# Ordering of the vector engine's early edge-weight passes, and placement of the scalar engine's count-block conversions relative to window output work

A Trainium2 kernel in raw Bass, reviewed for correctness before it was run.

## The reference

~~~python
import numpy as np
import jax
import jax.numpy as jnp
def _softmax(x, axis=-1):
    return jax.nn.softmax(x, axis=axis)
def _gelu(x):
    return jax.nn.gelu(x, approximate=True)
def _silu(x):
    return jax.nn.silu(x)
def _sigmoid(x):
    return jax.nn.sigmoid(x)
def _layernorm(x, axis=-1, eps=1e-05):
    m = jnp.mean(x, axis=axis, keepdims=True)
    v = jnp.var(x, axis=axis, keepdims=True)
    return (x - m) / jnp.sqrt(v + eps)
def _scatter_add(tgt, idx, src, axis=0):
    return tgt.at[idx].add(src)
def _segment_sum(src, seg, n):
    return jax.ops.segment_sum(src, seg, n)
kernel_name = 'mk_gnn_resnorm_d2_gnn_r16_66db2a'
def setup_inputs(seed: int=0):
    np.random.seed(seed)
    _w = jnp.asarray
    def _rec_inputs():
        import jax
        import jax.numpy as jnp
        _gk = jax.random.key(seed)
        x = -0.0003713 + 1 * jax.random.normal(jax.random.fold_in(_gk, 1), (3125, 256), jnp.float32)
        src = jax.random.randint(jax.random.fold_in(_gk, 2), (100000,), 0, 3125, jnp.int32)
        dst = jnp.minimum((3125 * jax.random.uniform(jax.random.fold_in(_gk, 3), (100000,)) ** 2.0).astype(jnp.int32), 49999)
        _o = jnp.argsort(dst, stable=True)
        src = src[_o]
        dst = dst[_o]
        edge_type_4 = jax.random.randint(jax.random.fold_in(_gk, 12), (100000,), 0, 4, jnp.int32)
        return (x, src, dst, edge_type_4)
    x, src, dst, edge_type_4 = _rec_inputs()
    def _L0_gnn_setup():
        import jax, jax.numpy as jnp
        import numpy as np
        N_NODES = 3125
        key = jax.random.key(seed)
        k1, k2, k3 = jax.random.split(key, 3)
        x = jax.random.normal(k1, (N_NODES, 256), dtype=jnp.float32)
        W = jax.random.normal(k2, (256, 256), dtype=jnp.float32) * (1.0 / np.sqrt(256))
        edge_index = jax.random.randint(k3, (2, 100000), 0, N_NODES, dtype=jnp.int64)
        return {'x': x, 'W': W, 'edge_index': edge_index}
    _L0_gnn_all = _L0_gnn_setup()
    _L0_gnn_in = {k: v for k, v in _L0_gnn_all.items() if k in ('W',)}
    del _L0_gnn_all
    def _L1_gnn_setup():
        import jax, jax.numpy as jnp
        import numpy as np
        N_NODES = 3125
        N_EDGES = 50000
        DIM = 256
        DEPTH = 4
        N_REL = 4
        EPS = 1e-05
        def _rgcn_layer(X, W, root, bias, gamma, beta, src, dst, etype, inv_deg):
            h = jnp.einsum('ni,rio->rno', X, W)
            msg = h[etype, src] * inv_deg[:, None]
            agg = jax.ops.segment_sum(msg, dst, num_segments=X.shape[0])
            out = agg + X @ root + bias
            mu = jnp.mean(out, axis=-1, keepdims=True)
            var = jnp.mean(jnp.square(out - mu), axis=-1, keepdims=True)
            out = (out - mu) * jax.lax.rsqrt(var + EPS) * gamma + beta
            out = jax.nn.elu(out)
            return out + X
        key = jax.random.key(seed)
        ks = jax.random.split(key, 8)
        scale = 1.0 / np.sqrt(DIM)
        return {'node_embedding': jax.random.normal(ks[0], (N_NODES, DIM), jnp.float32), 'weights': jax.random.normal(ks[1], (DEPTH, N_REL, DIM, DIM), jnp.float32) * scale, 'roots': jax.random.normal(ks[2], (DEPTH, DIM, DIM), jnp.float32) * scale, 'biases': jax.random.normal(ks[3], (DEPTH, DIM), jnp.float32) * 0.01, 'ln_gamma': jnp.ones((DEPTH, DIM), jnp.float32), 'ln_beta': jnp.zeros((DEPTH, DIM), jnp.float32), 'edge_index': jax.random.randint(ks[4], (2, N_EDGES), 0, N_NODES, jnp.int32), 'edge_type': jax.random.randint(ks[5], (N_EDGES,), 0, N_REL, jnp.int32)}
    _L1_gnn_all = _L1_gnn_setup()
    _L1_gnn_in = {k: v for k, v in _L1_gnn_all.items() if k in ('weights', 'roots', 'biases', 'ln_gamma', 'ln_beta')}
    del _L1_gnn_all
    return {'x': x, 'src': src, 'dst': dst, 'edge_type_4': edge_type_4, 'L0_gnn_W': _L0_gnn_in['W'], 'L1_gnn_weights': _L1_gnn_in['weights'], 'L1_gnn_roots': _L1_gnn_in['roots'], 'L1_gnn_biases': _L1_gnn_in['biases'], 'L1_gnn_ln_gamma': _L1_gnn_in['ln_gamma'], 'L1_gnn_ln_beta': _L1_gnn_in['ln_beta']}
def reference(x, src, dst, edge_type_4, L0_gnn_W, L1_gnn_weights, L1_gnn_roots, L1_gnn_biases, L1_gnn_ln_gamma, L1_gnn_ln_beta):
    import jax
    import jax.numpy as jnp
    def _L0_gnn_ref(x, W, edge_index):
        import jax, jax.numpy as jnp
        import numpy as np
        N_NODES = 3125
        N = x.shape[0]
        src, dst = (edge_index[0], edge_index[1])
        h = x @ W
        deg = jax.ops.segment_sum(jnp.ones_like(dst, dtype=h.dtype), dst, num_segments=N)
        deg_inv_sqrt = jnp.where(deg > 0, jax.lax.rsqrt(jnp.maximum(deg, 1)), 0.0)
        norm = deg_inv_sqrt[src] * deg_inv_sqrt[dst]
        msgs = h[src] * norm[:, None]
        out = jax.ops.segment_sum(msgs, dst, num_segments=N)
        return out
    def _L1_gnn_ref(node_embedding, weights, roots, biases, ln_gamma, ln_beta, edge_index, edge_type):
        import jax, jax.numpy as jnp
        import numpy as np
        N_NODES = 3125
        N_EDGES = 50000
        DIM = 256
        DEPTH = 4
        N_REL = 4
        EPS = 1e-05
        def _rgcn_layer(X, W, root, bias, gamma, beta, src, dst, etype, inv_deg):
            h = jnp.einsum('ni,rio->rno', X, W)
            msg = h[etype, src] * inv_deg[:, None]
            agg = jax.ops.segment_sum(msg, dst, num_segments=X.shape[0])
            out = agg + X @ root + bias
            mu = jnp.mean(out, axis=-1, keepdims=True)
            var = jnp.mean(jnp.square(out - mu), axis=-1, keepdims=True)
            out = (out - mu) * jax.lax.rsqrt(var + EPS) * gamma + beta
            out = jax.nn.elu(out)
            return out + X
        src, dst = (edge_index[0], edge_index[1])
        cnt = jnp.zeros((node_embedding.shape[0], N_REL), node_embedding.dtype)
        cnt = cnt.at[dst, edge_type].add(1.0)
        inv_deg = 1.0 / jnp.maximum(cnt[dst, edge_type], 1.0)
        X = node_embedding
        for l in range(DEPTH):
            X = _rgcn_layer(X, weights[l], roots[l], biases[l], ln_gamma[l], ln_beta[l], src, dst, edge_type, inv_deg)
        return X
    edge_index = jnp.stack([src, dst])
    x = _layernorm(x + _L0_gnn_ref(x, L0_gnn_W, edge_index), axis=-1)
    x = _layernorm(x + _L1_gnn_ref(x, L1_gnn_weights, L1_gnn_roots, L1_gnn_biases, L1_gnn_ln_gamma, L1_gnn_ln_beta, edge_index, edge_type_4), axis=-1)
    return x
_drawn_inputs = setup_inputs
def setup_inputs(seed=0):
    import zlib
    import numpy as np
    out = dict(_drawn_inputs(seed))
    spreads = {'L1_gnn_ln_gamma': (1.0, 0.2), 'L1_gnn_ln_beta': (0.0, 0.1)}
    factors = {'L1_gnn_biases': 8.0}
    for name, (base, spread) in spreads.items():
        noise = np.random.default_rng([zlib.crc32(name.encode()), seed]).standard_normal(out[name].shape)
        drawn = base * np.exp(spread * noise) if base else spread * noise
        out[name] = jnp.asarray(drawn.astype(out[name].dtype))
    for name, factor in factors.items():
        out[name] = (out[name] * factor).astype(out[name].dtype)
    return out
~~~

## The kernel before

This version failed with a data race:

~~~text
RaceCondition: Single-core race (core 0)
WRITE(found) without proper synchronization with prior op WRITE(found) which is DVE instruction #1284, but this WRITE is only synchronized with DVE instructions through #1275.
Prior Instruction I-59309 : DVE TensorScalarPtr out=[dt.float16@found_set:[[512, 128], [1, 512]], dt.float32@weight_set:[[618, 128], [1, 1]]] in=[dt.float32@iota_set:[[512, 128], [1, 512]], dt.float32@key_set:[[618, 128], [1, 1]], dt.float32@arena_set:R[DVE_tmp_59314][[19200, 128], [3200, 4], [1, 128]]] op0=AluOpType.is_equal reverse0=False op1=AluOpType.mult reverse1=False apply_transpose=False is_tensor_scalar_addr=False is_scalar_tensor_tensor=True is_tensor_tensor_scan=False negate_second_output=False 
Current Instruction I-59319 : DVE TensorScalarPtr out=[dt.float16@found_set:[[512, 128], [1, 512]], dt.float32@weight_set+2:[[618, 128], [1, 1]]] in=[dt.float32@iota_set:[[512, 128], [1, 512]], dt.float32@key_set+2:[[618, 128], [1, 1]], dt.float32@arena_set:R[DVE_tmp_59324][[19200, 128], [3200, 4], [1, 128]]] op0=AluOpType.is_equal reverse0=False op1=AluOpType.mult reverse1=False apply_transpose=False is_tensor_scalar_addr=False is_scalar_tensor_tensor=True is_tensor_tensor_scan=False negate_second_output=False 
~~~

Parts that the change does not touch are left out, as marked.

~~~python
import concourse.bass as bass
from concourse import mybir
from contextlib import ExitStack
def build_program(nc, x, src, dst, etype, w0, weights, roots, biases, gammas, betas, out,
                  h0_table, h_tables, inv_dram, x1_dram, placed_dram):
    f32, f16, i32 = mybir.dt.float32, mybir.dt.float16, mybir.dt.int32
    i16 = mybir.dt.int16
    ALU = mybir.AluOpType
    ACT = mybir.ActivationFunctionType
    AXX = mybir.AxisListType.X
    N, D = x.shape
    E = src.shape[0]
    L, R = weights.shape[0], weights.shape[1]
    P = 128
    NW = -(-N // P)
    TAIL = N - (NW - 1) * P
    NPAD = NW * P
    KT = D // P
    EP = 125
    EC = E // EP
    assert EP * EC == E
    KH, H = 3, 2
    K = KH * H
    NDE = E * K // NW
    NT = (E - NDE + NW * (P - 1)) // P
    DT = (NDE + NW * H * (P - 1)) // P
    DT += (NT + DT) % 2
    NTA = NT + DT
    NB = NW * (1 + H)
    ND = NW * H
    HALF = 8
    BODY = 2 * HALF
    MSGS = 16
    RING = MSGS + 4
    WINS = 8
    AW = KH * R * P
    AF = 3
    OH = 4
    FEW = 4
    DA = 5
    NOWHERE = 2 * AW
    done_at = [(j + 1) * NT // NW for j in range(NW)]
    NPS = 4
    SB = 8
    SU = 2 * SB
    SM = 5
    SS = SB - SM
    SR = 2 * SM
    HB = NTA // 2
    WB = NT // 2
    assert HB * 2 == NTA and WB * 2 == NT and HB <= 512 and EC % SU == 0
    CW = 5
    NC = NW // CW
    SLOT = (0, 1, 0, 1, 2)
    CD = CW * D
    EPS = 1e-5
    LOWBITS = 9
    LOW = 1 << LOWBITS
    placed_dram = nc.dram_tensor("placed_rows", (P * NTA, 2), f32, kind="Internal").ap()
    count_dram = nc.dram_tensor("count_blocks", (ND, P, AW), i16, kind="Internal").ap()
    ctx = ExitStack()
    with ctx:
        def sb(name, shape, dt=f32):
            return ctx.enter_context(nc.sbuf_tensor(name, shape, dt))
        def sem(name):
            return ctx.enter_context(nc.semaphore(name))
# ... lines 67 to 79 left out
        X = sb("X", [P, NW * D])
# ... lines 81 to 87 left out
        EM = 32
# ... lines 89 to 94 left out
        zeros16 = sb("zeros16", [P, R * P], f16)
        d_key = sb("d_key", [P, DT])
        d_slot = sb("d_slot", [P, DT])
        end_i = sb("end_i", [1, ND], i32)
        top_i = sb("top_i", [1, K], i32)
# ... lines 100 to 118 left out
        assert K <= len(hcache0)
        sets_i = hout[0:1, 1, D:D + 2 * DT].bitcast(i32)
        after_i = hout[0:1, 1, D + 2 * DT:D + 3 * DT].bitcast(i32)
        edges_i = hout[0:1, 3, D:D + 2 * DT].bitcast(i32)
        is_new = hout[0:1, 3, D + 2 * DT:D + 3 * DT].bitcast(i32)
        set_i, step_i, open_i, shut_i = (v.rearrange("p (t v) -> p t v", v=2)[:, :, k]
                                         for v in (sets_i, edges_i) for k in range(2))
        assert D + 3 * DT <= R * D
        slots = [msg[:, k, :] for k in range(MSGS)] + [hout[:, CW - 1, k * D:(k + 1) * D]
                                                       for k in range(RING - MSGS)]
        y_win, e_win, x_win = (hout[:, 3, k * D:(k + 1) * D] for k in range(3))
        at = [0]
        def tmp(cols, dt=f32):
            a = arena[0:EP, at[0]:at[0] + cols]
            at[0] += cols
            return a if dt is f32 else a.bitcast(dt)
        src_i, dst_i, typ_i = tmp(EC, i32), tmp(EC, i32), tmp(EC, i32)
        t1_i, t2_i = tmp(EC, i32), tmp(EC, i32)
# ... lines 137 to 140 left out
        EX = EC + SB
# ... lines 142 to 161 left out
        placed = flat[:, 0:2 * NTA].rearrange("p (t v) -> p t v", v=2)
        assert 2 * NTA + NT + DT <= EM * P
        win_ge = flat[0:NW, 2 * NTA:2 * NTA + NT]
        begun_ge = flat[0:ND, 2 * NTA + NT:2 * NTA + NT + DT]
        a_i, b_i, c_i, e_i = (msg[:, 4 * k:4 * k + 4, :].rearrange("p a b -> p (a b)")[:, 0:NTA]
                              .bitcast(i32) for k in range(4))
        pairs = [flat[:, k * (P * R + P * KH) // 2:(k + 1) * (P * R + P * KH) // 2].bitcast(f16)
                 for k in range(OH)]
        key_hot = [v[:, 0:P * R] for v in pairs]
        src_hot = [v[:, P * R:P * R + P * KH] for v in pairs]
        assert OH * (P * R + P * KH) // 2 <= BODY * P
        spare = [D]
        def small(p, cols, dt=f32):
            a = hout[0:p, 0, spare[0]:spare[0] + cols]
            spare[0] += cols
            assert spare[0] <= R * D
            return a if dt is f32 else a.bitcast(dt)
        tot = sb("tot", [P, NB])
        tot_s = sb("tot_s", [P, NW])
# ... lines 181 to 209 left out
        psum = ctx.enter_context(nc.psum_tensor("psum", [P, 8 * 512], f32))
# ... lines 211 to 246 left out
        s_hw = [sem(f"s_hw{j}") for j in range(CW)]
        s_msg = [sem(f"s_msg{k}") for k in range(RING)]
        s_em = sem("s_em")
        s_mm = sem("s_mm")
        s_acc = sem("s_acc")
        s_min = sem("s_min")
        s_exp = sem("s_exp")
        s_apart = sem("s_apart")
        s_h0 = sem("s_h0")
        s_lane = sem("s_lane")
        s_ab = sem("s_ab")
        s_sq = sem("s_sq")
        s_first = sem("s_first")
        s_nmr = sem("s_nmr")
        s_x1w = sem("s_x1w")
        s_x1 = sem("s_x1")
        s_step = sem("s_step")
        s_var = sem("s_var")
        s_wsd = sem("s_wsd")
        s_xn = sem("s_xn")
        s_xc = sem("s_xc")
        s_tw = sem("s_tw")
        s_xe = sem("s_xe")
        s_hm = sem("s_hm")
        s_half = sem("s_half")
        s_half_out = sem("s_half_out")
        s_ev = sem("s_ev")
        s_hs = sem("s_hs")
        s_fin = sem("s_fin")
        s_fsd = sem("s_fsd")
        s_rank = sem("s_rank")
        s_wcol = sem("s_wcol")
        s_wmm = sem("s_wmm")
        s_clear = sem("s_clear")
        s_cleared = sem("s_cleared")
        s_rows = sem("s_rows")
        s_scat = [sem(f"s_scat{b}") for b in range(2)]
        s_back = sem("s_back")
        s_win = sem("s_win")
        s_decoded = sem("s_decoded")
        s_oh = sem("s_oh")
        s_built = sem("s_built")
        s_free = sem("s_free")
        s_stored = [sem(f"s_stored{h}") for h in range(H)]
        s_counts = [sem(f"s_counts{h}") for h in range(H)]
        s_conv = sem("s_conv")
        s_used = sem("s_used")
        s_hc = sem("s_hc")
        s_dstep = sem("s_dstep")
        s_dense = sem("s_dense")
        s_outn = sem("s_outn")
        s_out = sem("s_out")
        MM0 = BODY
        ACC0 = NPS
        BUF = 2
        SORT0 = SU
        ONE0 = 1
        NFIRST, NSTEP, NFIN = 3, 5, 5
        block = ctx.enter_context(nc.Block())
        def cols(tensor, start, n):
            return tensor[:, bass.ds(start, n)]
        def window_at(eng, j):
            return nc.values_load_multi_w_load_instructions(
                order_i[0:1, bass.ds(j, 1)], engines=[eng], min_val=0, max_val=NW - 1,
                skip_runtime_bounds_check_because="a window's number is below NW")[1][0]
        def window_at_tile(t):
            return nc.values_load_multi_w_load_instructions(
                win_i[0:1, t:t + 1], engines=[mybir.EngineType.DVE], min_val=0, max_val=NW - 1,
                skip_runtime_bounds_check_because="a tile's window is below NW")[1][0]
        def dense_tile(j, i):
            d = done_at[j - 1] if j else 0
            return d + 1 + i * 16 // (K * R) if j else 14 + i * 7 // (K * R)
        def put(work, t, step):
            work.setdefault(t, []).append(step)
        def run(work, t):
            for step in work.get(t, ()):
                step()
        def apart(eng):
            eng.sem_inc(s_apart, 1)
        @block.sync
        def _(sp):
            for lst, at_ in ((src, src_i), (dst, dst_i), (etype, typ_i)):
                sp.dma_start(at_, lst.rearrange("(p t) -> p t", p=EP)).then_inc(s_edges, 16)
            xv = X[:, :].rearrange("p (w d) -> p w d", w=NW)
            sp.dma_start(xv[:, 0:NW - 1, :],
                         x[0:(NW - 1) * P, :].rearrange("(w p) d -> p w d", p=P)).then_inc(s_x, 16)
            sp.wait_ge(s_xpad, 1)
# ... lines 334 to 373 left out
            def load_cache(q):
                for i in range(K):
                    c = nc.values_load_multi_w_load_instructions(
                        top_i[0:1, i:i + 1], engines=[mybir.EngineType.SP], min_val=0,
                        max_val=NW - 1,
                        skip_runtime_bounds_check_because="a chunk's number is below NW")[1][0]
                    if q == 0:
                        sp.dma_start(hcache0[i], h0_view[bass.ds(c, 1), :, :]
                                     .rearrange("w p o -> (w p) o")).then_inc(s_hc, 16)
                    else:
                        sp.dma_start(hcache[:, i, :, :], h_views[q % 2][bass.ds(c, 1), :, :, :]
                                     .rearrange("w p r o -> (w p) r o")).then_inc(s_hc, 16)
# ... lines 386 to 424 left out
        def _(pool):
# ... lines 426 to 455 left out
            def gather(q, table, rows):
                if q == 0:
                    pool.wait_ge(s_decoded, 1)
                    for j in range(CW):
                        pool.wait_ge(s_hw[j], 16 * NC)
                else:
                    pool.wait_ge(s_hs, (q * NW + ONE0) * 16)
                for t in range(NT):
# ... lines 464 to 474 left out
        def _(pe):
            pe.wait_ge(s_const, 1)
            pe.sem_inc(s_hmm, BUF)
            def transpose_window(w):
                c, j = divmod(w, CW)
                pe.wait_ge(s_xt, w + (BUF if j == 0 else BUF - 1))
                for k in range(KT):
                    tp = pe.transpose(xt_ps[j % 2][:, k * P:(k + 1) * P],
# ... lines 483 to 545 left out
            def window_work(q, work):
                first = 15 if q else 11
                for j in range(NW):
                    n, at0 = q * NW + j, done_at[j] + first
                    put(work, at0, lambda n=n: window_transposed(q, n))
                    for i in range(2 * KT):
                        h, k = divmod(i, KT)
                        put(work, NT if j == NW - 2 else at0 + 4 + i,
                            lambda n=n, h=h, k=k: window_product(q, n, h, k))
                    for k in range(KT):
                        put(work, NT if j == NW - 2 else at0 + 7 + 2 * KT + k,
                            lambda n=n, k=k: window_root(q, n, k))
            def dense_product(q, j, i):
# ... lines 559 to 566 left out
                if q:
                    to, first = dense_ps[r // 2][:, r % 2 * D:(r % 2 + 1) * D], r % 2 == 0
                    last = r % 2 == 1
                    rows = hcache[:, c, r, :]
                else:
                    to, first, rows = dense_ps[0][:, 0:D], r == 0, hcache0[c]
                    last = r == R - 1
# ... lines 574 to 577 left out
            def aggregate(q):
# ... lines 579 to 583 left out
                for j in range(NW):
                    for i in range(K * R):
                        put(work, dense_tile(j, i), lambda j=j, i=i: dense_product(q, j, i))
                for t in range(NT):
                    n = q * NT + t
# ... lines 589 to 592 left out
                    pe.matmul(agg_ps[n % NPS][:, 0:D], emat[:, n % BODY, :], slots[n % RING],
                              start=True, stop=True).then_inc(s_mm, 1)
                for late in sorted(work):
                    if late >= NT:
                        run(work, late)
            first_products()
            pe.wait_ge(s_wcol, 1)
            for half in range(2):
                pe.matmul(banks[6 + half][0:1, 0:WB], order_col[:, :],
                          win_ge[:, half * WB:(half + 1) * WB], start=True, stop=True)
            pe.matmul(misc_ps[0:1, 0:DT], ones[0:ND, 0:1], begun_ge, start=True, stop=True
                      ).then_inc(s_wmm, 1)
            pe.wait_ge(s_hev, BUF + NW)
# ... lines 606 to 632 left out
            def begin_set(at):
                return pe.matmul(cols(psum, at, R * P), zeros16[:, 0:P], zeros16[:, :],
                                 start=True, stop=False)
            def end_set(at):
                return pe.matmul(cols(psum, at, 1), zeros16[:, 0:P], zeros16[:, 0:1],
                                 start=False, stop=True)
            def bank_at(first, step, c):
                return nc.s_assert_within(first + step * c if c else first, 0, NOWHERE,
                                          skip_runtime_bounds_check_because="its set or NOWHERE")
            def build_counts():
                begin_set(NOWHERE)
                for c in range(KH):
                    begin_set(c * R * P)
                for t in range(DT):
                    k = t % FEW
                    if k == 0:
                        part = slice(t, min(DT, t + FEW))
                        both = slice(2 * t, 2 * min(DT, t + FEW))
                        _, after = nc.values_load_multi_w_load_instructions(
                            after_i[0:1, part], engines=[mybir.EngineType.PE], min_val=1,
# ... lines 653 to 671 left out
                    for c in range(KH):
                        pe.matmul(cols(psum, at + c * R * P if c else at, R * P),
                                  src_hot[t % OH][:, c * P:(c + 1) * P], key_hot[t % OH],
                                  start=False, stop=False)
                end_set(NOWHERE)
# ... lines 677 to 684 left out
        def _(act):
# ... lines 686 to 697 left out
            def copy_chunk(c, last=False):
                for j in range(CW):
                    if not (last and j == CW - 1):
                        copy_transpose(c, j + 1)
                    act.wait_ge(s_hmm, c * CW + (BUF + j + 1))
# ... lines 703 to 729 left out
                act.wait_ge(s_hm, n + 1)
                act.copy(cols(acc, v * D, D), root_ps[:, 0:D]).then_inc(s_ev, 1)
            def final_sd(j):
                act.wait_ge(s_fin, j * NFIN + 4)
                act.activation(wsd[:, :], wmv[:, 1:2], ACT.Sqrt, bias=eps_col[:, :]
                               ).then_inc(s_fsd, 1)
            def load_counts(n, h):
                act.dma_start(counts[:, h, :], count_dram[n % NW * H + h, :, :]
                              ).then_inc(s_counts[h], 16)
            def convert(n, c):
                m, (h, k) = n * K + c, divmod(c, KH)
                if k == 0:
                    act.wait_ge(s_counts[h], (n + 1) * 16)
                if m >= AF:
                    act.wait_ge(s_used, m - AF + 1)
                act.copy(blocks[m % AF], counts[:, h, k * R * P:(k + 1) * R * P]
                         ).then_inc(s_conv, 1)
                if k == KH - 1 and n + 1 < (L + 1) * NW:
                    act.wait_ge(s_conv, m + 1)
                    load_counts(n + 1, h)
            def flush_counts():
                for b in range(ND):
                    if b % WINS == 0:
                        _, ends = nc.values_load_multi_w_load_instructions(
                            end_i[0:1, b:min(ND, b + WINS)],
                            engines=[mybir.EngineType.Activation], min_val=1, max_val=DT)
                    if b < ND - 1:
                        act.wait_ge(s_built, ends[b % WINS])
                    else:
                        act.wait_ge(s_built, DT)
                    if b >= H:
                        act.wait_ge(s_stored[b % H], b // H * 16)
                    for k in range(KH):
                        bank = banks[b % 2 * KH + k]
                        c = act.copy(counts[:, b % H, k * R * P:(k + 1) * R * P], bank)
                    c.then_inc(s_free, 1)
                    act.wait_ge(s_free, b + 3)
                    act.dma_start(count_dram[b, :, :], counts[:, b % H, :]
                                  ).then_inc(s_stored[b % H], 16)
                for h in range(H):
                    act.wait_ge(s_stored[h], NW * 16)
                for h in range(H):
                    load_counts(0, h)
            def window_out(n, v):
                for h in range(2):
                    window_half_out(n, h)
                window_root_out(n, v)
            def serve_messages(q, last=False):
                u = None
                for c in range(K):
                    convert(q * NW, c)
                for j in range(NW):
                    n = q * NW + j
                    v = window_at(mybir.EngineType.Activation, j)
                    if j + 1 < NW:
                        for c in range(AF):
                            convert(n + 1, c)
                    window_sd(n)
                    if j + 1 < NW:
                        for c in range(AF, K - 1):
                            convert(n + 1, c)
                    window_exp(n - NW)
                    if j + 1 < NW:
                        convert(n + 1, K - 1)
                    if last:
                        final_sd(j)
                    else:
                        if j == NW - 1:
                            window_out(n - 1, u)
                        u = v
                        window_features(n, v)
                        window_transposed(n)
                        if j != NW - 2:
                            window_out(n, v)
            def serve_first():
                number = {}
                def normalised(j):
                    number[j] = window_at(mybir.EngineType.Activation, j)
                    first_norm(j)
                    window_features(j, number[j])
                work = {}
                for j in range(NW):
                    at0 = done_at[j] + BODY
                    put(work, at0 + 3, lambda j=j: window_sd(j))
                    put(work, at0 + 8, lambda j=j: normalised(j))
                    put(work, at0 + 12, lambda j=j: window_transposed(j))
                    for h in range(2):
                        put(work, NT + BODY + 4 if j == NW - 2 else at0 + 18 + 2 * h,
                            lambda j=j, h=h: window_half_out(j, h))
                    put(work, NT + BODY + 4 if j == NW - 2 else at0 + 25,
                        lambda j=j: window_root_out(j, number[j]))
                for j in range(NW):
                    for c in range(K):
                        if c < AF:
                            t = dense_tile(j, 0)
                        elif j:
                            t = done_at[j - 1] + BODY + (4, 5, 9)[c - AF]
                        else:
                            t = dense_tile(j, (c - AF) * R + R - 1) + 3
                        put(work, t, lambda j=j, c=c: convert(j, c))
                for t0 in range(0, NT, HALF):
                    tiles = range(t0, min(NT, t0 + HALF))
                    if t0:
                        act.wait_ge(s_em, t0)
                    for i, t in enumerate(tiles):
                        a = act.activation(square[:, i * P:(i + 1) * P], iota[:, 0:P],
                                           ACT.Square, bias=neg_node[:, t:t + 1])
                    a.then_inc(s_sq, 1)
                    act.wait_ge(s_sq, t0 // HALF + 1)
                    for i, t in enumerate(tiles):
                        run(work, t)
                        if t >= BODY:
                            act.wait_ge(s_mm, MM0 + t + 1 - BODY)
                        act.activation(emat[:, t % BODY, :], square[:, i * P:(i + 1) * P],
                                       ACT.Relu, bias=ones[:, 0:1], scale=-1.0).then_inc(s_em, 1)
                for late in sorted(work):
                    if late >= NT:
                        run(work, late)
            copy_transpose(0, 0)
            with act.Fori(0, NC - 1) as c:
                copy_chunk(c)
            copy_chunk(NC - 1, last=True)
            act.wait_ge(s_lane, 1)
            def edge_values(i, again):
                for b in range(2):
                    if again:
                        act.wait_ge(s_scat[b], i * (16 * SS))
                    act.copy(idx[0:EP, b * SS:(b + 1) * SS],
                             row[:, bass.ds(i * SU + (b * SB + SM), SS)])
                    act.copy(leaving[:, b * SS:(b + 1) * SS, :],
                             record[:, bass.ds(i * SU + (b * SB + SM), SS), :]
                             ).then_inc(s_rows, 1)
                    act.wait_ge(s_lane, i * 2 + (b + 2))
                    for m in range(SM):
                        k, n = b * SB + m, b * SM + m
                        act.wait_ge(s_sort_mm, i * SU + (SORT0 + k + 1 - SU))
                        for slot, val in ((slot_a, val_a), (slot_b, val_b)):
                            a = act.activation(slot[:, n, :], lane_hot[:, b, m, :], ACT.Copy,
# ... lines 868 to 893 left out
        def _(dve):
# ... lines 895 to 999 left out
            done(dve.tensor_reduce(d_col[:, :], d_pick[:, :], AXX, ALU.add))
            done(dve.tensor_scalar(begun_ge, iota16[0:ND, 0:DT], d_col[:, :], None, ALU.is_ge))
            done(dve.tensor_tensor(pair_b, by_window(place[:, :]), over_windows(iota[:, 0:NW]),
                                   ALU.is_equal))
# ... lines 1004 to 1022 left out
            def hit_row(w, slot):
                return dve.tensor_scalar(hits[slot], d_hi, iota[0:EP, bass.ds(w, 1)], None,
                                         ALU.is_equal)
            dve.sem_inc(s_rank, 1)
# ... lines 1027 to 1050 left out
            for half in range(2):
                dve.tensor_copy(win_i[:, half * WB:(half + 1) * WB],
                                banks[6 + half][0:1, 0:WB])
            done(dve.tensor_copy(after_i, misc_ps[0:1, 0:DT]))
            done(dve.memset(is_new[:, 0:1], 0))
            done(dve.tensor_tensor(is_new[:, 1:DT], after_i[:, 1:DT], after_i[:, 0:DT - 1],
                                   ALU.subtract))
            done(dve.tensor_scalar(step_i, after_i, 1, None, ALU.bitwise_and))
# ... lines 1059 to 1068 left out
            def spread(v, t, n, s=SB):
                return (v[:, bass.ds(t, s)].rearrange("p (s n) -> p s n", n=1)
                        .to_broadcast([EP, s, n]))
            def lanes(n, s=SB):
                return (iota16[0:EP, 0:n].rearrange("p (s n) -> p s n", s=1)
                        .to_broadcast([EP, s, n]))
            def lane_part(b, t):
# ... lines 1076 to 1109 left out
            dve.scalar_tensor_tensor(dis[:, :], deg[:, :], 0.0, deg_s[:, :],
                                     ALU.is_gt, ALU.mult).then_inc(s_dis, 1)
            dve.wait_ge(s_inv_t, 1)
            dve.tensor_copy(inv_t[:, :], inv_ps[0:R * NW, 0:P]).then_inc(s_inv_s, 1)
            dve.wait_ge(s_back, 16)
            for b in range(2):
                half = slice(b * HB, (b + 1) * HB)
                dve.tensor_tensor(a_i[:, half], sa_ps[b][:, 0:HB], placed[:, half, 0], ALU.add)
                done(dve.scalar_tensor_tensor(b_i[:, half], sb_ps[b][:, 0:HB], -1.0,
                                              placed[:, half, 1], ALU.add, ALU.add))
            done(dve.tensor_scalar(c_i, b_i, 0, None, ALU.max))
            done(dve.tensor_scalar(c_i, c_i, 7, LOWBITS, ALU.bitwise_and,
                                   ALU.logical_shift_left))
            done(dve.tensor_scalar(e_i, a_i, 2, None, ALU.arith_shift_right))
            done(dve.tensor_tensor(c_i, e_i, c_i, ALU.bitwise_or))
            done(dve.tensor_scalar(b_i, b_i, 3, None, ALU.arith_shift_right))
            done(dve.tensor_scalar(a_i, a_i, 3, None, ALU.bitwise_and))
            done(dve.tensor_copy(node[:, :], b_i[:, 0:NT]))
            done(dve.tensor_scalar(neg_node[:, :], node[:, :], -1.0, None, ALU.mult))
            done(dve.tensor_copy(g_src[:, :], c_i[:, 0:NT]))
            dve.scalar_tensor_tensor(g_rel[:, :], a_i[:, 0:NT], float(NPAD), g_src[:, :],
                                     ALU.mult, ALU.add)
            done(dve.scalar_tensor_tensor(key[:, :], a_i[:, 0:NT], float(P), node[:, :],
                                          ALU.mult, ALU.add))
            a_d, b_d, c_d, e_d = (v[:, NT:NTA] for v in (a_i, b_i, c_i, e_i))
            done(dve.scalar_tensor_tensor(d_key[:, :], a_d, float(P), b_d, ALU.mult, ALU.add))
            done(dve.tensor_scalar(e_d, c_d, P - 1, None, ALU.bitwise_and))
            done(dve.tensor_copy(d_slot[:, :], e_d))
            done(dve.tensor_scalar(c_d, c_d, 7, None, ALU.arith_shift_right))
            chunk, part = e_d.bitcast(f32), a_d.bitcast(f32)
            done(dve.tensor_copy(chunk, c_d))
            for i in range(K):
                if i % KH:
                    done(dve.tensor_scalar(part, chunk, top[:, i:i + 1], float(i % KH * P),
                                           ALU.is_equal, ALU.mult))
                    done(dve.tensor_tensor(d_slot[:, :], d_slot[:, :], part, ALU.add))
            dve.sem_inc(s_decoded, 1)
            dve.wait_ge(s_decoded, 1)
            dve.wait_ge(s_h0, NW)
            dve.memset(acc, 0.0).then_inc(s_acc, ACC0)
            inv_v = inv_b.rearrange("p (r w d) -> p r w d", r=R, w=NW)
            key_v = iota[:, :].rearrange("p (r d) -> p r d", r=R)
            def edge_weights(t, w):
                dve.scalar_tensor_tensor(
                    found[:, :, :], key_v, key[:, t:t + 1],
                    inv_v[:, :, bass.ds(w, 1), :].rearrange("p r w d -> p r (w d)"),
                    ALU.is_equal, ALU.mult, accum_out=weight[:, t:t + 1])
            early = [t * NT // DT for t in range(DT)]
            for t in range(DT):
                if t >= OH:
                    dve.wait_ge(s_built, t - OH + 1)
                dve.tensor_scalar(src_hot[t % OH], iota16[:, 0:KH * P], d_slot[:, t:t + 1], None,
                                  ALU.is_equal)
                dve.tensor_scalar(key_hot[t % OH], iota16[:, 0:R * P], d_key[:, t:t + 1], None,
                                  ALU.is_equal).then_inc(s_oh, 1)
                if t == OH:
                    dve.wait_ge(s_inv_b, 16)
                    for late in range(OH):
                        edge_weights(early[late], window_at_tile(early[late]))
                if t >= OH:
                    edge_weights(early[t], window_at_tile(early[t]))
            def edge_matrix(q, t):
                n = q * NT + t
                dve.tensor_scalar(emat[:, n % BODY, :], iota[:, 0:P], node[:, t:t + 1],
                                  weight[:, t:t + 1], ALU.is_equal, ALU.mult).then_inc(s_em, 1)
            def add_tiles(q, work):
                for t in range(NT):
                    n = q * NT + t
                    if t % WINS == 0:
                        _, wins = nc.values_load_multi_w_load_instructions(
                            win_i[0:1, t:min(NT, t + WINS)],
                            engines=[mybir.EngineType.DVE], min_val=0, max_val=NW - 1,
                            skip_runtime_bounds_check_because="a tile's window is below NW")
                    w = wins[t % WINS]
                    dve.wait_ge(s_acc, ACC0 + n)
                    if q == 0:
                        if t not in early:
                            edge_weights(t, w)
                    elif t + HALF < NT:
                        edge_matrix(q, t + HALF)
                    dve.wait_ge(s_mm, MM0 + n + 1)
                    a = cols(acc, w * D, D)
                    dve.tensor_tensor(a, a, agg_ps[n % NPS][:, 0:D], ALU.add).then_inc(s_acc, 1)
                    if t + 1 in work:
                        work[t + 1]()
                for at in sorted(work):
                    if at > NT:
                        work[at]()
            def first_work(n, v):
                def after(i):
                    dve.wait_ge(s_first, n * NFIRST + i)
                def scaled():
                    dve.wait_ge(s_acc, ACC0 + done_at[n])
                    dve.wait_ge(s_xc, n + ONE0)
                    dve.scalar_tensor_tensor(y_win, cols(acc, v * D, D), cols(dis, v, 1),
                                             cols(X, v * D, D), ALU.mult, ALU.add
                                             ).then_inc(s_first, 1)
                def partial():
                    after(1)
                    dve.bn_stats(wstats[:, :], y_win).then_inc(s_first, 1)
                def variance():
                    after(2)
                    apart(dve)
                    dve.bn_aggr(wmv[:, :], wstats[:, :]).then_inc(s_var, 1)
                def inverse():
                    dve.wait_ge(s_wsd, n + 1)
                    dve.reciprocal(wrstd[:, :], wsd[:, :]).then_inc(s_first, 1)
                    after(3)
                    dve.wait_ge(s_var, n + 1)
                    dve.scalar_tensor_tensor(wnmr[:, :], wmv[:, 0:1], -1.0, wrstd[:, :],
                                             ALU.mult, ALU.mult).then_inc(s_nmr, 1)
                return {0: scaled, 1: partial, 2: variance, 6: inverse}
            def window_work(q, j, v):
                m = (q - 1) * NW + j
                n = q * NW + j
                a, x_old = cols(acc, v * D, D), cols(X, v * D, D)
                mean_, var_in = wmv[:, 0:1], wstats[:, :]
                def step(ins):
                    ins.then_inc(s_step, 1)
                def after(i):
                    dve.wait_ge(s_step, m * NSTEP + i)
                def partial():
                    dve.wait_ge(s_acc, ACC0 + q * NT + done_at[j])
                    step(dve.bn_stats(var_in, a))
                def variance():
# ... lines 1235 to 1263 left out
                if q < L:
                    return work
                def own(i):
                    dve.wait_ge(s_fin, j * NFIN + i)
# ... lines 1268 to 1288 left out
                work.update({11: sum_of_layers, 13: final_variance, 16: final_inverse,
                             17: final_norm})
                return work
            def dense_added(q, j):
                n, v = q * NW + j, window_at(mybir.EngineType.DVE, j)
                a = cols(acc, v * D, D)
                dve.wait_ge(s_used, (n + 1) * K)
                dve.wait_ge(s_acc, ACC0 + q * NT + done_at[j] - DA)
                if q == 0:
                    dve.tensor_tensor(a, a, dense_ps[0][:, 0:D], ALU.add).then_inc(s_dense, 1)
                else:
                    for r in range(R):
                        if r:
                            dve.wait_ge(s_dstep, (n - NW) * (R - 1) + r)
                        s = dve.scalar_tensor_tensor(
                            a, dense_ps[r // 2][:, r % 2 * D:(r % 2 + 1) * D],
                            cols(inv, v + r * NW, 1), a, ALU.mult, ALU.add)
                        s.then_inc(s_dstep if r < R - 1 else s_dense, 1)
                dve.wait_ge(s_dense, n + 1)
            def window_steps(q):
                parts = {}
                def begun(j):
                    v = window_at(mybir.EngineType.DVE, j)
                    parts[j] = window_work(q, j, v) if q else first_work(j, v)
                    parts[j][0]()
                steps = {}
                after = sorted(window_work(q, 0, 0) if q else first_work(0, 0))
                for j in range(NW):
                    steps[done_at[j] - DA] = lambda j=j: dense_added(q, j)
                    for i in after:
                        steps[done_at[j] + i] = ((lambda j=j: begun(j)) if i == 0 else
                                                 (lambda j=j, i=i: parts[j][i]()))
                return steps
            def messages(q):
                if q > 0:
# ... lines 1324 to 1329 left out
_INS = ['x', 'src', 'dst', 'edge_type_4', 'L0_gnn_W', 'L1_gnn_weights', 'L1_gnn_roots',
        'L1_gnn_biases', 'L1_gnn_ln_gamma', 'L1_gnn_ln_beta']
def kernel(**inputs):
# ... lines 1333 to 1338 left out
    for name in _INS:
        a = _np.ascontiguousarray(inputs[name])
        arrays[f"in_{name}_dram"] = a
        args.append(nc.dram_tensor(f"in_{name}_dram", a.shape, mybir.dt.from_np(a.dtype),
# ... lines 1343 to 1346 left out
    out = nc.dram_tensor("out_0_dram", (n, d), f32, kind="ExternalOutput").ap()
    h0_table = nc.dram_tensor("h0_table", (rows, d), f32, kind="Internal").ap()
    h_tables = [nc.dram_tensor(f"h_table{i}", (r * rows, d), f32, kind="Internal").ap()
                for i in range(2)]
    inv_dram = nc.dram_tensor("inv_dram", (r * rows // 128, 128), f32, kind="Internal").ap()
    x1_dram = nc.dram_tensor("x1_dram", (rows, d), f32, kind="Internal").ap()
    tiles = (inputs['src'].shape[0] + (rows // 128) * 127) // 128
    placed = nc.dram_tensor("placed_dram", (128 * tiles, 2), f32, kind="Internal").ap()
    build_program(nc, *args, out, h0_table, h_tables, inv_dram, x1_dram, placed)
    res = _run(nc, [arrays], core_ids=[0])
    return res.results[0]["out_0_dram"]
~~~

## The change

Edge weights for a spread of tiles are computed while the dense count blocks are being built, one per count tile, each ordered behind the previous one by a new semaphore `s_weight`. The four early tiles that used to be done in a burst go back to the first aggregation pass. On the scalar engine, the first three count-block conversions of a window are issued one window ahead, between the half outputs and the root output. In the first layer they move to four tiles later, so that the tensor engine always finds its blocks and the scalar engine never waits on work that needs a later step of its own.

~~~diff
--- before.py
+++ after.py
@@ -286,8 +286,9 @@
         s_decoded = sem("s_decoded")
         s_oh = sem("s_oh")
         s_built = sem("s_built")
         s_free = sem("s_free")
+        s_weight = sem("s_weight")
         s_stored = [sem(f"s_stored{h}") for h in range(H)]
         s_counts = [sem(f"s_counts{h}") for h in range(H)]
         s_conv = sem("s_conv")
         s_used = sem("s_used")
@@ -769,22 +770,22 @@
                 for h in range(H):
                     act.wait_ge(s_stored[h], NW * 16)
                 for h in range(H):
                     load_counts(0, h)
-            def window_out(n, v):
+            def window_out(n, v, ahead=None):
                 for h in range(2):
                     window_half_out(n, h)
+                if ahead is not None:
+                    for c in range(AF):
+                        convert(ahead, c)
                 window_root_out(n, v)
             def serve_messages(q, last=False):
                 u = None
-                for c in range(K):
-                    convert(q * NW, c)
+                for c in range(K + AF):
+                    convert(q * NW + c // K, c % K)
                 for j in range(NW):
                     n = q * NW + j
                     v = window_at(mybir.EngineType.Activation, j)
-                    if j + 1 < NW:
-                        for c in range(AF):
-                            convert(n + 1, c)
                     window_sd(n)
                     if j + 1 < NW:
                         for c in range(AF, K - 1):
                             convert(n + 1, c)
@@ -792,16 +793,19 @@
                     if j + 1 < NW:
                         convert(n + 1, K - 1)
                     if last:
                         final_sd(j)
+                        if j + 2 < NW:
+                            for c in range(AF):
+                                convert(n + 2, c)
                     else:
                         if j == NW - 1:
                             window_out(n - 1, u)
                         u = v
                         window_features(n, v)
                         window_transposed(n)
                         if j != NW - 2:
-                            window_out(n, v)
+                            window_out(n, v, n + 2 if j + 2 < NW else None)
             def serve_first():
                 number = {}
                 def normalised(j):
                     number[j] = window_at(mybir.EngineType.Activation, j)
@@ -820,9 +824,9 @@
                         lambda j=j: window_root_out(j, number[j]))
                 for j in range(NW):
                     for c in range(K):
                         if c < AF:
-                            t = dense_tile(j, 0)
+                            t = done_at[j - 1] + 5 if j else dense_tile(j, 0)
                         elif j:
                             t = done_at[j - 1] + BODY + (4, 5, 9)[c - AF]
                         else:
                             t = dense_tile(j, (c - AF) * R + R - 1) + 3
@@ -1149,9 +1153,9 @@
             dve.memset(acc, 0.0).then_inc(s_acc, ACC0)
             inv_v = inv_b.rearrange("p (r w d) -> p r w d", r=R, w=NW)
             key_v = iota[:, :].rearrange("p (r d) -> p r d", r=R)
             def edge_weights(t, w):
-                dve.scalar_tensor_tensor(
+                return dve.scalar_tensor_tensor(
                     found[:, :, :], key_v, key[:, t:t + 1],
                     inv_v[:, :, bass.ds(w, 1), :].rearrange("p r w d -> p r (w d)"),
                     ALU.is_equal, ALU.mult, accum_out=weight[:, t:t + 1])
             early = [t * NT // DT for t in range(DT)]
@@ -1163,12 +1167,14 @@
                 dve.tensor_scalar(key_hot[t % OH], iota16[:, 0:R * P], d_key[:, t:t + 1], None,
                                   ALU.is_equal).then_inc(s_oh, 1)
                 if t == OH:
                     dve.wait_ge(s_inv_b, 16)
-                    for late in range(OH):
-                        edge_weights(early[late], window_at_tile(early[late]))
                 if t >= OH:
-                    edge_weights(early[t], window_at_tile(early[t]))
+                    w = window_at_tile(early[t])
+                    if t > OH:
+                        dve.wait_ge(s_weight, t - OH)
+                    edge_weights(early[t], w).then_inc(s_weight, 1)
+            dve.wait_ge(s_weight, DT - OH)
             def edge_matrix(q, t):
                 n = q * NT + t
                 dve.tensor_scalar(emat[:, n % BODY, :], iota[:, 0:P], node[:, t:t + 1],
                                   weight[:, t:t + 1], ALU.is_equal, ALU.mult).then_inc(s_em, 1)
@@ -1182,9 +1188,9 @@
                             skip_runtime_bounds_check_because="a tile's window is below NW")
                     w = wins[t % WINS]
                     dve.wait_ge(s_acc, ACC0 + n)
                     if q == 0:
-                        if t not in early:
+                        if t not in early[OH:]:
                             edge_weights(t, w)
                     elif t + HALF < NT:
                         edge_matrix(q, t + HALF)
                     dve.wait_ge(s_mm, MM0 + n + 1)
~~~

## The check

The check is the build for the chip, then a run in the instruction-level simulator with its race detector on. The run must end, and the outputs must be finite and agree with the reference within bounds. The ways it can end:

A. it passes
B. a data race: two accesses to the same memory (SBUF, PSUM or DRAM) that nothing orders, a PSUM bank conflict among them
C. a semaphore race: a wait that different increments can meet, or an increment or clear that is not ordered with a wait and can change what the wait sees
D. deadlock or hang: instructions wait on each other for ever, whether the build finds the cycle, the simulator stops, or the run times out
E. NaN or inf turns up in an output or on the way
F. wrong values: finite, but they differ from the reference by more than the check allows
G. a read of memory that was never written or still holds another tile's data, or an access out of bounds
H. the build refuses the kernel: no space, an operand or instruction that the hardware rules do not allow, or a check of the builder such as low-precision accumulation
I. the chip stops the program with an error

## The review, before the run

**Vector engine, `found` and `weight`.** The old failure was two back-to-back writes of `found` with no wait between them.

With N=3125 and E=100000, NW=25, NT=618 and DT=238. The first early pass, at t=OH=4, waits on nothing of its own and raises `s_weight` to 1. Pass t waits `s_weight >= t - OH`, exactly the number of earlier passes. The closing `dve.wait_ge(s_weight, DT - OH)` waits for 234, and t=4..237 gives 234 increments.

In `add_tiles`, each `edge_weights` follows `dve.wait_ge(s_acc, ACC0 + n)`. That value is reached only by tile n-1's add, which is issued after tile n-1's `edge_weights`. The detector credits the wait on that add with the vector compute instructions issued before the add ("through #1275"), so this chain is closed.

**Coverage.** `early` is strictly increasing (0, 2, 5, 7, 10, ...). Tiles in `early[OH:]` are done early. Tiles 0, 2, 5 and 7 now pass the test `t not in early[OH:]`. Every column of `weight` is written once before layer 1 reads it. `s_inv_b` is still waited on at t == OH, before the first read of `inv_v`.

**Conversion order.** `serve_messages` now issues (0,0..5) and (1,0..2) first. Iteration j then issues (j+1,3..5) and (j+2,0..2). The index m rises by one with no gap or repeat. j=NW-3 supplies the last window, and j=NW-2 and NW-1 issue none ahead. The last layer uses the `j + 2 < NW` branch after `final_sd`.

`blocks[m % AF]` is reused only behind `s_used >= m - AF + 1`. Each `counts` half is reloaded only after its conversions, with one load in flight per `s_counts[h]`.

**Deadlock, layers 1 and up.** Write d for `done_at[j]`; windows are 24 or 25 tiles apart.
- The tensor engine runs dense products of window j+1 at d+1..d+16, half products at d+19..d+22 and root products at d+26 and d+27.
- Window j+2's dense products begin at d+25 or d+26, possibly before the root is finished. Its conversions must therefore not follow `window_root_out(n, v)`.
- They now sit after the half outputs (d+22) and need only blocks released by d+16. They cannot block there.
- The nine leading conversions need the tensor engine to reach tile 20. Layer q's first window transpose is at tile 39, so no later scalar step is visibly required by then.

**Deadlock, layer 0.** Write d' for `done_at[j-2]` and d for `done_at[j-1]`.
- Conversion (j,2) needs window j-1's last product, at tensor tile d'+16.
- On the way, the tensor engine meets window j-2's half product at d'+15. That needs the scalar engine's `window_transposed`, at scalar tile d'+28, which is d+3 or d+4.
- The new slot d+5 comes after it. The former d+1 came before it.
- (j-1,5) is at d'+25, which is d or d+1, so order holds. The first window's slots are 14, 17, 19 and 20, and window 1 starts at 29.
- At the end, (24,0..2) is at 598, after `window_transposed(22)` at 596. (24,5) is at 618, in the late list.

**Safe on inspection.** No shape, dtype or PSUM address changes. `edge_weights` now returns its instruction, so `.then_inc` is valid. With one more semaphore the visible list stays below the 256 on the core, of which some are reserved. The arithmetic of each weight is unchanged.

**Least trust.** The dense, half and root schedule over the whole run deserves the least trust. The earlier version stopped at about vector instruction 1284, so count flushing and all aggregation lie beyond what its result showed. The waits inside `dense_product`, `window_product` and later vector window steps are not visible; the argument assumes they guard the buffers their semaphores name. A missed cycle or a hidden race there is the main remaining risk.

Chances: A 0.64, B 0.11, C 0.03, D 0.11, E 0.01, F 0.05, G 0.02, H 0.02, I 0.01.

Forecast: A.

## The result

The version passed the check. It also gave the right result on a Trainium2 chip.

## Why

**The writes of `found`.** The earlier run's report names the fault that the change had to mend. It named a write of `weight_set` and then a write of `weight_set+2`. These are columns 0 and 2, which are `early[0]` and `early[1]` of the burst at `t == OH`. In the code, nothing stood between them on the vector engine except register work for the window number.

The report's "only synchronized with DVE instructions through #1275" fits a count. Between #1275 and #1284 lie the eight one-hot builds of t=1 to 4, two per trip. That makes #1275 the `key_hot` build of t=0, which `dve.wait_ge(s_built, t - OH + 1)` covers at t=4. The tensor engine's progress on one-hots therefore never covered a weight pass issued later.

The new code orders the passes directly. NT is 618, DT is 238 and OH is 4. Pass t waits for `s_weight` to reach t-4, which is the number of passes in trips 4 to t-1. Each pass adds one, so the closing `dve.wait_ge(s_weight, DT - OH)` asks for 234 and receives 234.

On the code printed, that closing wait is needed. The first pass of `add_tiles`, for tile 0, waits only for `s_acc` at `ACC0`, and `dve.memset(acc, 0.0).then_inc(s_acc, ACC0)` meets that before the early loop. Without the closing wait, tile 0's write of `found` would follow trip 237's with nothing to order it (not run). Later tiles wait for the previous tile's add, which is issued after that tile's weight pass.

**Coverage of `weight`.** The early trips now write only `early[4:]`. The test `t not in early[OH:]` gives tiles 0, 2, 5 and 7 back to the first aggregation. Had the test stayed `t not in early`, no pass in the printed code would have written those four columns before layer 1, which builds its edge matrices from `weight` (not run).

**Conversions in layer 0.** Let d' be `done_at[j-2]` and d be `done_at[j-1]`, 24 or 25 apart. Conversion (j,2) waits for window j-1's last product, at tensor tile d'+16. Earlier in tensor order, at d'+15, is window j-2's first half product. By its name it needs the scalar engine's `window_transposed`, at scalar tile d'+28, which is d+3 or d+4.

The old slot d+1 put the conversion before that step in scalar order. The scalar engine would then wait on a tensor product standing behind one that waits on a later scalar step. The new slot d+5 comes after it. A slot of d+3 would again be too early where the gap is 24 (not run).

**Conversions in later layers.** Let d be `done_at[j]`. On the tensor engine, window j+2's dense products begin at d+25 or d+26, ahead of window j's last root product at d+27. On the scalar engine, the old order put `window_root_out`, with `act.wait_ge(s_hm, n + 1)`, before window j+2's conversions. The new order puts the three conversions before it. From the tensor engine they need only blocks released by d+16.

The index m still rises by one. Nine conversions lead the layer, then each iteration adds chunks 3 to 5 of the next window and 0 to 2 of the one after, as long as those windows exist. This matters because `s_used` is counted by m.

**Not settled.** No run shows the conversion moves left out. The earlier version stopped at the race, so the two cycles in its conversion order are inferred from tile numbers. They also assume, from code left out, that the dense products wait on `s_conv` and raise `s_used`, that the half products wait on the scalar engine's `window_transposed`, and that the root product raises `s_hm`. The pass shows that the new order ran to its end without a deadlock, not that each move was required.

## On a chip

A simulator pass shows one set of timings, and the VectorE page of the Trainium skill reports that on the chip a dependent vector instruction with no wait can read stale data. Here the weight passes carry such waits in the code, and the reported Trainium2 run also gave the right result. Nothing shown says how many chip runs were made or with which inputs.

## The review in hindsight

The forecast was right. The deciding step was the count of `s_weight`: "Pass t waits `s_weight >= t - OH`, exactly the number of earlier passes", with 234 increments against the closing wait of 234. It was joined to the reading of "through #1275", which makes one `s_acc` wait cover the previous tile's weight pass.

The second useful step was placing the conversions by tile number on both engines. It gave d+5 against `window_transposed` at d+3 or d+4, and conversions against the root product at d+26 and d+27. That closed the deadlock suspicion as far as the visible code allowed.

One small gap is that the closing wait was counted but not justified. The `s_acc` wait for tile 0 is met by the `memset` before the early loop, so in the printed code only `dve.wait_ge(s_weight, DT - OH)` orders tile 0 behind the last early pass, and the review's "reached only by tile n-1's add" does not hold for tile 0. The review kept a real share for deadlock because the waits inside the products were not visible, which was a fair weight.

## What to carry to other kernels

When the vector engine writes the same scratch tile in successive instructions, check that a wait or an explicit drain covers the previous writer itself. A wait on another engine's progress covers nothing that the waiting engine issued after the instructions which that progress had waited for. Where such a chain hands over to a loop with its own semaphore, check which instruction first satisfies that loop's opening wait. When work is moved within one engine's order, number the steps on both engines and see that nothing waits on a step standing behind one that needs a later step of the waiter.
